# A change to a kernel

A Trainium2 kernel in raw Bass. Each change is traced through the code before it is run; then its result is given, and at the end why.

## The inputs

From the reference program:

~~~python
kernel_name = 'mk_decoder_preln_d1_seqx_r4_0e5453'
~~~

The reference program's inputs, by name, type and shape:

~~~text
x: float32 [8, 512, 256]
ctx_1024: float32 [8, 512, 256]
L0_attn_W_A: float32 [16, 256]
L0_attn_W_V: float32 [256, 256]
L0_attn_W_O: float32 [256, 256]
L0_attn_b_O: float32 [256]
L0_xattn_WK: float32 [256, 256]
L0_xattn_WV: float32 [256, 256]
L0_xattn_WQ: float32 [256, 256]
L0_ffn_router_w: float32 [256, 16]
L0_ffn_wg_r: float32 [16, 256, 64]
L0_ffn_wu_r: float32 [16, 256, 64]
L0_ffn_wd_r: float32 [16, 64, 256]
L0_ffn_wg_s: float32 [2, 256, 128]
L0_ffn_wu_s: float32 [2, 256, 128]
L0_ffn_wd_s: float32 [2, 128, 256]
~~~

## The kernel

This version passes the check below. Parts that the changes do not touch are left out, as marked.

~~~python
from contextlib import ExitStack
import concourse.bass as bass
from concourse import mybir
P = 128
ALU = mybir.AluOpType
ACT = mybir.ActivationFunctionType
AX = mybir.AxisListType
F32 = mybir.dt.float32
F16 = mybir.dt.float16
BF16 = mybir.dt.bfloat16
U32 = mybir.dt.uint32
I32 = mybir.dt.int32
B, S, E = 8, 512, 256
H, D = 16, 16
NE, MR = 16, 64
C = S // P
K2 = E // P
# ... lines 18 to 24 left out
SLOTS = 3
X_H = 256.0
X_W = 64.0
X_Z = 4096.0
X_V = 16.0
X_MIX = 64.0
# ... lines 31 to 34 left out
X_MID = 16.0
TURNED = ["mix.0", "mix.1", "combT", "h2.0", "h2.1", "pt0", "pt1", "pt2", "pt3", "h3.0", "h3.1", "h1.0", "h1.1", "none"]
SCORE = ["z", "g0", "g1", "g2", "s0", "s1", "g3", "s2", "g4", "s3", "g5", "g6", "g7", "g8", "g9", "none"]
# ... lines 38 to 45 stand in the diff
        self.sem, self.per_round, self.before = sem, per_round, before
    def at(self, n, count):
        return n * self.per_round + (count + self.before)
class Banks:
    def __init__(self, order, banks, ready, taken):
# ... lines 51 to 54 left out
        self.ready, self.taken = Signal(ready, n, n), Signal(taken, n, n)
    def bank(self, use):
        return self.banks[self.order.index(use) % 2]
    def is_ready(self, it, use):
        return self.ready.at(it, self.order.index(use) + 1)
    def was_ready(self, it, use):
        return self.ready.at(it, self.order.index(use) + 1 - len(self.order))
    def is_taken(self, it, use):
        return self.taken.at(it, self.order.index(use) + 1)
    def is_free(self, it, use):
        return self.taken.at(it, self.order.index(use) - 1)
    def reach(self, eng, signal, it, use=None):
        key = (id(eng), signal is self.ready)
        at = self.reached.get(key, 0)
        to = len(self.order) if use is None else self.order.index(use)
        if to > at:
            eng.wait_ge(signal.sem, signal.at(it, at))
            eng.sem_inc(signal.sem, to - at)
        self.reached[key] = 0 if use is None else to + 1
    def fill(self, pe, it, use):
        self.reach(pe, self.ready, it, use)
        pe.wait_ge(self.taken.sem, self.is_free(it, use))
    def take(self, dve, it, use):
        self.reach(dve, self.taken, it, use)
    def begin(self, eng, signal, use):
        eng.sem_inc(signal.sem, self.order.index(use))
        self.reached[(id(eng), signal is self.ready)] = self.order.index(use)
def three_passes(pe, out, stationary, moving, start, stop, **kw):
    pe.matmul(out, stationary[0], moving[0], start=start, stop=False, **kw)
    pe.matmul(out, stationary[0], moving[1], start=False, stop=False, **kw)
    return pe.matmul(out, stationary[1], moving[0], start=False, stop=stop, **kw)
def decoder_layer(nc, x, ctxT, wa, wv, wo, bo, wq, wk, wvx, rw, gu_s, wd_s, gu_r, wd_r, out):
    with ExitStack() as ctx:
        def sb(name, shape, dt=F32):
            return ctx.enter_context(nc.sbuf_tensor(name, shape, dt))
        def bank(name, shape=(P, 512), dt=F32):
            return ctx.enter_context(nc.psum_tensor(name, list(shape), dt))
        def sem(name):
            return ctx.enter_context(nc.semaphore(name))
        def sig(name, per_batch, before=0):
# ... lines 95 to 102 left out
        w_r = sb("w_r", [P, 2, K2, NE], F16)
# ... lines 104 to 115 left out
        x_bo = sb("x_bo", [P, C, E])
# ... lines 117 to 127 left out
        cT_in = sb("cT_in", [P, K2, S])
# ... lines 129 to 133 left out
        x_res = sb("x_res", [P, C, E])
# ... lines 135 to 145 left out
        h3T = sb("h3T", [P, 2, K2, S], F16)
        logit = sb("logit", [P, C, NE])
# ... lines 148 to 164 left out
        mid = sb("mid", [P, 2, SLOTS, S], F16)
# ... lines 166 to 184 left out
        pieces = [(n, slice(None), slice(None)) for n in range(names.index("gu_r"))]
        pieces += [(names.index("gu_r"), slice(k, k + 1), slice(at, at + NR // 2))
                   for k in range(K2) for at in range(0, NR, NR // 2)]
        pieces += [(names.index("wd_r"), slice(at, at + PAIRS // 2), slice(None)) for at in range(0, PAIRS, PAIRS // 2)]
        borrowed = {"gu_s": (x_out, 0), "wd_s": (h3, 0), "wo": (h3, 2), "wvx": (x_res, 0)}
        stage = sb("stage", [P, sum(k * n for name, _, _, k, n in loads if name not in borrowed)])
        staged, at = {}, 0
        for name, _, _, k, n in loads:
            if name in borrowed:
                buffer, c = borrowed[name]
                flat = buffer[:, c:c + k * n // E].rearrange("p c e -> p (c e)")
            else:
                flat = stage[:, at:at + k * n]
# ... lines 198 to 212 stand in the diff
        wide = bank("wide", [P, 2, 512])
        comb_dram = nc.dram_tensor("comb_scratch", [NE, S], F32, kind="Internal").ap()
        q_dram = nc.dram_tensor("q_scratch", [B, P, 2 * K2 * S], F16, kind="Internal").ap()
        v_dram = nc.dram_tensor("v_scratch", [B, P, 2 * C * E], F16, kind="Internal").ap()
        z_dram = nc.dram_tensor("z_scratch", [B, 2 * H, ZROW], F16, kind="Internal").ap()
# ... lines 218 to 222 left out
        qk_lo = sem("qk_lo")
        const_made = sem("const_made")
        pads_stored = sem("pads_stored")
# ... lines 226 to 232 stand in the diff
        toep_loaded = sig("toep_loaded", 32)
        y_stored = sig("y_stored", 16, 16)
        stats_done = [sig(f"stats_done{n}", 1) for n in range(3)]
# ... lines 236 to 240 left out
        c_hi = sig("c_hi", K2)
        c_split = sig("c_split", K2)
        ctx_ready = sig("ctx_ready", UNITS)
        ctx_hi = sig("ctx_hi", UNITS)
        ctx_taken = sig("ctx_taken", UNITS)
# ... lines 246 to 277 left out
        def hold(eng, signal, value):
            eng.wait_ge(signal.sem, value)
            eng.sem_inc(held[eng.engine], 1)
        def backwards(row):
            return row.rearrange("p (c t) -> p c t", t=P)[:, :, ::-1]
        def parts(t, *index):
            return [t[(slice(None), a, *index)] for a in range(2)]
        def iterations(eng, iteration, start=1):
            if start <= 0:
# ... lines 287 to 293 stand in the diff
            iteration(B + 1, False, False, True, False)
        def context_unit(n, u, half):
            if u < K2:
                return pairs[n][0][:, half, u], X_Q / X_QK
            return (pairs[n][1][:, half, 2 * (u - K2):2 * (u - K2) + 2].rearrange("p c e -> p (c e)"), X_VX / X_W)
        block = ctx.enter_context(nc.Block())
        @block.sync
        def _(sp):
            def load_x(b):
                sp.wait_ge(h_ready[0].sem, h_ready[0].at(b, 0))
                sp.wait_ge(x_biased.sem, x_biased.at(b, 0))
# ... lines 305 to 318 stand in the diff
            load_x(0)
            for n, (name, src, _, _, _) in enumerate(loads):
                sp.dma_start(staged[name], src.rearrange("(k p) n -> p k n", p=P)).then_inc(w_loaded[n], 16)
                if name == "wk":
                    load_context(0)
                    sp.dma_start(b_o[:], bo.partition_broadcast(P)).then_inc(bo_loaded, 16)
                if name == "wo":
                    sp.wait_ge(const_made, 1)
                    sp.dma_start(z_dram.rearrange("b r s -> (b r) s")[:, 0:PAD].rearrange("(n p) s -> p n s", p=P),
# ... lines 328 to 334 stand in the diff
                                 z_parts[:]).then_inc(z_stored.sem, 16)
                if d:
                    sp.wait_ge(turned.taken.sem, turned.is_taken(it, "combT"))
                    sp.dma_start(comb_dram, combT[:]).then_inc(comb_stored.sem, 16)
                    sp.wait_ge(comb_stored.sem, comb_stored.at(it - 2, 16))
                    for at in range(0, PAIRS, PAIRS // 2):
                        for g in range(2):
                            rows_of = bass.AP(comb_dram.tensor, comb_dram.offset + (2 * at + g) * S,
                                              [[0, MR], [2 * S, PAIRS // 2], [1, S]])
                            sp.dma_start(comb_rows[MR * g:MR * g + MR, at:at + PAIRS // 2], rows_of)\
                                .then_inc(comb_loaded[2 * at // PAIRS].sem, 16)
                if f and m and not d:
                    load_context(5)
                if f:
                    sp.wait_ge(z_stored.sem, z_stored.at(it, 16))
                    if not m:
                        sp.wait_ge(pads_stored, 16)
                    if m:
                        sp.wait_ge(mix_ready.sem, mix_ready.at(it - 1, 2))
                    for a in range(2):
                        src = z_dram[it, a * H:(a + 1) * H, PAD - P + 1:ZROW]
                        skewed = bass.AP(src.tensor, src.offset, [[1, P], [ZROW, H], [1, S]])
                        sp.dma_start(toep[:, a], skewed).then_inc(toep_loaded.sem, 16)
                if f and not m:
                    load_context(2)
                    load_context(3)
                    store_context(1)
                    load_context(4)
                if n and m:
# ... lines 364 to 376 stand in the diff
                    sp.wait_ge(y_taken.sem, y_taken.at(it - 2, 1))
                    sp.dma_start(out[it - 2].rearrange("(c p) e -> p c e", p=P), x_out[:]).then_inc(y_stored.sem, 16)
            iteration(0, True, False, False, True)
            iteration(1, True, True, False, True)
            sp.wait_ge(w_lo, len(pieces))
            iterations(sp, iteration, 2)
            sp.wait_ge(y_stored.sem, y_stored.at(B, 0))
        @block.gpsimd
        def _(pool):
# ... lines 386 to 389 left out
            pool.iota(expert_no_i[:], pattern=[[1, NE]], base=0, channel_multiplier=0).then_inc(const_made, 1)
# ... lines 391 to 401 left out
            def reciprocal_deviation(b, n):
                hold(pool, aggr_done[n], aggr_done[n].at(b, 1))
                pool.tensor_scalar(var_eps[n][:], mean_var[n][:, :, 1], EPS, X_H ** -2, ALU.add,
                                   ALU.mult).then_inc(eps_added[n].sem, 1)
                pool.wait_ge(eps_added[n].sem, eps_added[n].at(b, 1))
                pool.tensor_tensor(rstd[n][:], var_eps[n][:], minus_half[:], ALU.pow).then_inc(rstd_done[n].sem, 1)
            def part_mid(b, j):
                pool.wait_ge(mid_hi.sem, mid_hi.at(b, j + 1))
                pool.tensor_tensor(mid[:, 1, j % SLOTS], gated[:, j % SLOTS], mid[:, 0, j % SLOTS],
                                   ALU.subtract).then_inc(mid_split.sem, 1)
            def add_bias(b):
                pool.wait_ge(bo_loaded, 16)
                for c in range(C):
                    last = pool.tensor_tensor(x_bo[:, c], x_in[:, c], b_o[:], ALU.add)
                last.then_inc(x_biased.sem, 1)
# ... lines 417 to 425 stand in the diff
                if f and not d:
                    part_context_columns(2 * m)
                if f:
                    if m:
                        pool.wait_ge(z_stored.sem, z_stored.at(it, 0))
                    hold(pool, score.taken, score.is_taken(it, "z"))
                    pool.tensor_scalar(z_norm[:], z_exp[:], z_rsum[:], X_Z, ALU.mult, ALU.mult)\
                        .then_inc(z_scaled.sem, 1)
                    hold(pool, z_scaled, z_scaled.at(it, 1))
                    pool.tensor_copy(z_parts[:, 0], z_norm[:]).then_inc(z_scaled.sem, 1)
                    pool.wait_ge(z_scaled.sem, z_scaled.at(it, 2))
                    pool.tensor_tensor(z_parts[:, 1], z_norm[:], z_parts[:, 0], ALU.subtract).then_inc(z_split.sem, 1)
                if d:
                    pool.wait_ge(h_ready[2].sem, h_ready[2].at(it - 2, 1))
                    hold(pool, y_stored, y_stored.at(it - 2, 0))
                    pool.tensor_copy(x_out[:], x_res[:]).then_inc(x_kept.sem, 1)
                if d:
                    part_mid(it - 2, 0)
                if first:
                    part_context_columns(3)
                if m:
                    reciprocal_deviation(it - 1, 1)
                if f and m:
                    pool.wait_ge(rows.taken.sem, rows.is_taken(it, "o2"))
                    add_bias(it)
                for j in range(MID):
                    if d and j:
# ... lines 453 to 463 stand in the diff
        @block.scalar
        def _(act):
            act.sem_inc(mix_taken.sem, 2)
            act.sem_inc(y_stored.sem, 16)
            def part_weights(some):
                for i in some:
# ... lines 470 to 472 left out
                    act.activation(dst[:, 0, k, at], staged[name][:, k, at], ACT.Copy, scale=X_W).then_inc(w_hi, 1)
            def part_product():
                for k in range(K2):
                    act.wait_ge(qk_product, k + 1)
                    act.activation(w_qk[:, 0, k], wide[:, k, 0:E], ACT.Copy,
                                   scale=X_QK / (X_W * X_W * 16)).then_inc(qk_hi, 1)
            def part_turned(it, b, dst, hi, use, scale=1.0, reverse=False):
                for k in range(K2):
                    act.wait_ge(turned.ready.sem, turned.is_ready(it, f"{use}.{k}"))
                    src = turned.bank(f"{use}.{k}")[:]
                    act.activation(dst[:, 0, k], backwards(src) if reverse else src, ACT.Copy,
                                   scale=scale).then_inc(hi.sem, 1)
            def take_mix(b, g):
                act.wait_ge(mix_ready.sem, mix_ready.at(b, g + 1))
                act.activation(mix[:, :, P * g:P * g + P].rearrange("p c (h d) -> p h c d", d=D),
                               wide[:, g].rearrange("p (h c d) -> p h c d", c=C, d=D),
                               ACT.Copy, scale=X_MIX / (X_Z * X_V)).then_inc(mix_taken.sem, 1)
            def part_values(it, b, c):
                act.wait_ge(rows.ready.sem, rows.is_ready(it, f"v{c}"))
# ... lines 492 to 505 stand in the diff
                    act.activation(dst, wide[:, u % 2], ACT.Copy, scale=scale).then_inc(ctx_hi.sem, 1)
            def exp_scores(it, b, c):
                act.wait_ge(score_maxed.sem, score_maxed.at(b, c + 1))
                n = P * (c + 1)
                act.activation(prob[:, c % 2, 0:n], score.bank(f"s{c}")[:, 0:n], ACT.Exp, bias=s_bias[:, c:c + 1],
                               scale=1 / (X_Q * X_H), accum_out=s_sum[:, c:c + 1]).then_inc(prob_ready.sem, 1)
            def part_prob(it, b, c):
                act.wait_ge(turned.ready.sem, turned.is_ready(it, f"pt{c}"))
                n = P * (c + 1)
                act.activation(probT[:, 0, c % 2, 0:n], turned.bank(f"pt{c}")[:, 0:n], ACT.Copy,
                               scale=X_P).then_inc(probT_hi.sem, 1)
            def tanh(it, b, j):
                act.wait_ge(mid_split.sem, mid_split.at(b, j + 1 - SLOTS))
                act.wait_ge(score.ready.sem, score.is_ready(it, f"g{j}"))
                act.activation(gated[:, j % SLOTS], score.bank(f"g{j}")[:], ACT.Tanh,
                               scale=0.5 / (X_H * X_W)).then_inc(tanh_done.sem, 1)
# ... lines 522 to 528 stand in the diff
                    part_weights(range(12, 14))
                    part_context(1, (2, 3))
                    part_weights(range(14, len(pieces)))
                if f:
                    act.wait_ge(z_maxed.sem, z_maxed.at(it, 2))
                    act.activation(z_exp[:], backwards(score.bank("z")[0:H, :]), ACT.Exp, bias=z_bias[:],
                                   scale=D ** -0.5 / (X_H * X_W), accum_out=z_sum[:]).then_inc(z_exped.sem, 1)
                if first:
                    part_context_columns(3)
# ... lines 538 to 547 left out
                if first:
                    act.wait_ge(ctx_stored[1], 32)
# ... lines 550 to 553 left out
                if f and not m:
                    part_context_columns(1)
                    part_weights(range(MIDDLE, 10))
                    part_context(0, (0, 1))
# ... lines 558 to 568 stand in the diff
                    part_context_columns(4)
                if m:
                    part_turned(it, it - 1, h2T, h2T_hi, "h2")
                    exp_scores(it, it - 1, 0)
# ... lines 573 to 580 stand in the diff
                            exp_scores(it, it - 1, j - 1)
# ... lines 582 to 589 stand in the diff
                    part_mid(it - 2, MID - 1)
                if n:
                    part_turned(it, it + 1, h1T, h1T_hi, "h1", reverse=True)
                if f and not m:
                    part_context_columns(2)
# ... lines 595 to 598 left out
            part_context_columns(0)
            iteration(0, True, False, False, True)
            iterations(act, iteration)
        @block.vector
        def _(dve):
            turned.begin(dve, turned.taken, "h1.0")
            for banks in (score, rows):
                dve.sem_inc(banks.taken.sem, len(banks.order))
# ... lines 607 to 609 left out
            def part_weights(some):
                for i in some:
# ... lines 612 to 614 left out
                    dve.scalar_tensor_tensor(dst[:, 1, k, at], staged[name][:, k, at], X_W, dst[:, 0, k, at],
                                             ALU.mult, ALU.subtract).then_inc(w_lo, 1)
            def part_product():
                for k in range(K2):
                    dve.wait_ge(qk_hi, k + 1)
                    dve.scalar_tensor_tensor(w_qk[:, 1, k], wide[:, k, 0:E], X_QK / (X_W * X_W * 16), w_qk[:, 0, k],
                                             ALU.mult, ALU.subtract).then_inc(qk_lo, 1)
            def statistics(n, src, blocks):
                for c in blocks:
                    last = dve.bn_stats(stats[n][:, c], src[:, c])
                return last
# ... lines 626 to 631 left out
            def normalise(b, it, n, src, dst, first=False):
                if not first:
                    dve.wait_ge(turned.ready.sem, turned.was_ready(it, f"h{n + 1}.1"))
# ... lines 635 to 639 left out
            def part_turned(it, b, dst, hi, use, reverse=False):
                for k in range(K2):
# ... lines 642 to 644 left out
                    dve.tensor_tensor(dst[:, 1, k], backwards(src) if reverse else src, dst[:, 0, k],
                                      ALU.subtract).then_inc(turned.taken.sem, 1)
            def part_values(it, b, c):
                rows.take(dve, it, f"v{c}")
                dve.wait_ge(val_hi.sem, val_hi.at(b, c // 2 + 1))
                dve.scalar_tensor_tensor(val[:, 1, c:c + 2].rearrange("p c e -> p (c e)"), rows.bank(f"v{c}")[:],
                                         X_V / (X_H * X_W), val[:, 0, c:c + 2].rearrange("p c e -> p (c e)"),
                                         ALU.mult, ALU.subtract).then_inc(rows.taken.sem, 1)
            def part_context(n, units):
                for u in units:
                    dve.wait_ge(ctx_hi.sem, ctx_hi.at(n, u + 1))
                    hi, scale = context_unit(n, u, 0)
                    lo, _ = context_unit(n, u, 1)
                    dve.scalar_tensor_tensor(lo, wide[:, u % 2], scale, hi, ALU.mult,
                                             ALU.subtract).then_inc(ctx_taken.sem, 1)
            def score_max(it, b, c):
                score.take(dve, it, f"s{c}")
                dve.wait_ge(score.ready.sem, score.is_ready(it, f"s{c}"))
                dve.reduce_max(s_nmax[:, c:c + 1], score.bank(f"s{c}")[:, 0:P * (c + 1)], AX.X,
                               negate=True).then_inc(row_max.sem, 1)
                dve.wait_ge(row_max.sem, row_max.at(b, c + 1))
                dve.tensor_scalar(s_bias[:, c:c + 1], s_nmax[:, c:c + 1], 1 / (X_Q * X_H), None,
                                  ALU.mult).then_inc(score_maxed.sem, 1)
            def score_sum(it, b, c):
                dve.wait_ge(prob_ready.sem, prob_ready.at(b, c + 1))
                dve.tensor_scalar(s_scaled[:, c:c + 1], s_sum[:, c:c + 1], X_P * X_VX, None,
                                  ALU.mult).then_inc(prob_scaled.sem, 1)
                dve.wait_ge(prob_scaled.sem, prob_scaled.at(b, c + 1))
                dve.reciprocal(s_rsum[:, c:c + 1], s_scaled[:, c:c + 1]).then_inc(score.taken.sem, 1)
            def part_prob(it, b, c):
# ... lines 675 to 677 left out
                dve.scalar_tensor_tensor(probT[:, 1, c % 2, 0:n], turned.bank(f"pt{c}")[:, 0:n], X_P,
                                         probT[:, 0, c % 2, 0:n], ALU.mult, ALU.subtract).then_inc(turned.taken.sem, 1)
            def attended(it, c):
                rows.take(dve, it, f"p{c}")
                dve.wait_ge(score.taken.sem, score.is_taken(it, f"s{c}"))
                dve.wait_ge(rows.ready.sem, rows.is_ready(it, f"p{c}"))
                dve.scalar_tensor_tensor(x_res[:, c], rows.bank(f"p{c}")[:, 0:E], s_rsum[:, c:c + 1], x_res[:, c],
                                         ALU.mult, ALU.add).then_inc(rows.taken.sem, 1)
            def gate(it, b, j):
# ... lines 687 to 690 left out
                dve.scalar_tensor_tensor(to, to, 1.0, score.bank(f"g{j}")[:], ALU.add,
                                         ALU.mult).then_inc(score.taken.sem, 1)
                dve.wait_ge(score.taken.sem, score.is_taken(it, f"g{j}"))
                if j >= NSH:
                    loaded = comb_loaded[2 * (j - NSH) // PAIRS]
                    dve.wait_ge(loaded.sem, loaded.at(b, 32))
                    dve.tensor_tensor(to, to, comb_rows[:, j - NSH], ALU.mult).then_inc(opened.sem, 1)
                    dve.wait_ge(opened.sem, opened.at(b, j - NSH + 1))
                dve.wait_ge(rows.ready.sem, rows.is_ready(it, f"u{j}"))
                dve.scalar_tensor_tensor(to, to, X_MID / (2 * (X_H * X_W) ** 2), rows.bank(f"u{j}")[:], ALU.mult,
                                         ALU.mult).then_inc(rows.taken.sem, 1)
                dve.wait_ge(rows.taken.sem, rows.is_taken(it, f"u{j}"))
                dve.sem_inc(gated_done.sem, 1)
            def route(it, b):
                rows.take(dve, it, "logit")
                dve.wait_ge(rows.ready.sem, rows.is_ready(it, "logit"))
                dve.tensor_scalar(logit[:], rows.bank("logit")[:, 0:C * NE].rearrange("p (c e) -> p c e", c=C),
                                  1 / (X_H * X_W), None, ALU.mult).then_inc(rows.taken.sem, 1)
# ... lines 709 to 721 left out
            def weigh(b):
# ... lines 723 to 726 left out
                dve.scalar_tensor_tensor(w_den[:], l_sum[:], 1e-9, w_one[:], ALU.mult, ALU.add).then_inc(weighed.sem, 1)
# ... lines 728 to 730 left out
                dve.tensor_tensor(w_2[:], w_1[:], e2[:], ALU.mult).then_inc(weighed.sem, 1)
                dve.wait_ge(weighed.sem, weighed.at(b, 6))
                for c in range(C):
                    dve.tensor_scalar(comb1[:, c], expert_no[:], top_f[:, c, 0:1], w_1[:, c:c + 1],
                                      ALU.is_equal, ALU.mult)
                    last = dve.tensor_scalar(comb2[:, c], expert_no[:], top_f[:, c, 1:2], w_2[:, c:c + 1],
                                             ALU.is_equal, ALU.mult)
# ... lines 738 to 740 left out
            def take_comb(it):
                turned.take(dve, it, "combT")
                dve.wait_ge(turned.ready.sem, turned.is_ready(it, "combT"))
                dve.tensor_copy(combT[:], turned.bank("combT")[0:NE, :]).then_inc(turned.taken.sem, 1)
# ... lines 745 to 751 stand in the diff
                    part_weights(range(12, 14))
                    part_context(1, (2, 3))
                    part_weights(range(14, len(pieces)))
                if f:
                    score.take(dve, it, "z")
                    dve.wait_ge(score.ready.sem, score.is_ready(it, "z"))
                    dve.reduce_max(z_nmax[:], score.bank("z")[0:H, :], AX.X, negate=True).then_inc(z_maxed.sem, 1)
                    dve.wait_ge(z_maxed.sem, z_maxed.at(it, 1))
                    dve.tensor_scalar(z_bias[:], z_nmax[:], D ** -0.5 / (X_H * X_W), None,
                                      ALU.mult).then_inc(z_maxed.sem, 1)
                if d:
                    route(it, it - 2)
                    if not m:
                        score.take(dve, it, "g0")
                        rows.take(dve, it, "u0")
                if f:
                    dve.wait_ge(z_exped.sem, z_exped.at(it, 1))
                    dve.reciprocal(z_rsum[:], z_sum[:]).then_inc(score.taken.sem, 1)
# ... lines 770 to 777 left out
                if f and not m:
# ... lines 779 to 782 left out
                    part_context(0, (0, 1))
                    part_weights(range(10, 11))
                    part_context(0, (2, 3))
                    part_weights(range(11, 12))
                if d and m:
                    take_comb(it)
                if d:
                    gate(it, it - 2, 0)
# ... lines 791 to 808 stand in the diff
                    part_context(2, (0, 1))
                if m:
                    normalise(it - 1, it, 1, x_res, h2)
                if first:
                    part_context(2, (2, 3))
                if d:
# ... lines 815 to 823 stand in the diff
                    if m:
                        at = j - AHEAD
                        if not d and at < C:
# ... lines 827 to 829 left out
                        if 0 <= at - 2 < C - 1:
                            hold(dve, rows.taken, rows.is_taken(it, f"p{at - 2}"))
                            statistics(2, x_res, [at - 2])
                        if d and at < C:
                            part_prob(it, it - 1, at)
                        if j - 1 < C:
                            score_max(it, it - 1, j - 1)
                            score_sum(it, it - 1, j - 1)
# ... lines 838 to 874 left out
        def _(pe):
            turned.begin(pe, turned.ready, "h1.0")
            for banks in (score, rows):
                pe.sem_inc(banks.ready.sem, len(banks.order))
            pe.wait_ge(const_made, 9)
            def turn(it, use, src):
                for k in range(K2):
# ... lines 882 to 885 left out
                    last.then_inc(turned.ready.sem, 1)
            def project(it, use, src, w):
# ... lines 888 to 893 left out
                last.then_inc(rows.ready.sem, 1)
            def context(n, units):
                if 0 in units:
                    pe.wait_ge(c_split.sem, c_split.at(n, K2))
                for u in units:
                    if ctx_taken.at(n, u - 1) > 0:
                        pe.wait_ge(ctx_taken.sem, ctx_taken.at(n, u - 1))
                    for c in range(2):
                        for k in range(K2):
                            if u < K2:
                                if c:
                                    continue
                                last = three_passes(pe, wide[:, u], parts(w_qk, k, slice(P * u, P * u + P)),
                                                    parts(cTs[n % 2], k, slice(None)), start=(k == 0),
                                                    stop=(k == K2 - 1))
                            else:
                                at = P * (2 * (u - K2) + c)
                                last = three_passes(pe, wide[:, u % 2, E * c:E * c + E],
                                                    parts(cTs[n % 2], k, slice(at, at + P)),
                                                    parts(w_vx, k, slice(None)), start=(k == 0), stop=(k == K2 - 1))
                    last.then_inc(ctx_ready.sem, 1)
            def toeplitz(it, b, g):
                if g == 0:
                    pe.wait_ge(toep_loaded.sem, toep_loaded.at(b, 32))
                    pe.wait_ge(rows.taken.sem, rows.is_taken(it - 1, "v2"))
# ... lines 919 to 927 left out
            def scores(it, c):
# ... lines 929 to 934 left out
                pe.matmul(to[:, n - P:n], ident16[:], future[:], start=False, stop=True,
                          skip_group_check=True).then_inc(score.ready.sem, 1)
            def turn_probs(it, b, c):
# ... lines 938 to 942 left out
                last.then_inc(turned.ready.sem, 1)
            def attend(it, c):
                rows.fill(pe, it, f"p{c}")
                pe.wait_ge(turned.taken.sem, turned.is_taken(it, f"pt{c}"))
# ... lines 947 to 949 left out
                last.then_inc(rows.ready.sem, 1)
            def gate_up(it, j):
                for at, banks, use in ((0, score, f"g{j}"), (P, rows, f"u{j}")):
                    banks.fill(pe, it, use)
                    for k in range(K2):
                        last = three_passes(pe, banks.bank(use)[:],
                                            parts(w_gu, k, slice(2 * P * j + at, 2 * P * j + at + P)),
                                            parts(h3T, k, slice(None)), start=(k == 0), stop=(k == K2 - 1))
                    last.then_inc(banks.ready.sem, 1)
            def turn_comb(it):
                turned.fill(pe, it, "combT")
                pe.wait_ge(weighed.sem, weighed.at(it - 2, 8))
                for c in range(C):
                    last = pe.transpose(turned.bank("combT")[0:NE, P * c:P * c + P], comb[:, c], ident[:])
                last.then_inc(turned.ready.sem, 1)
            def down(b, j):
                pe.wait_ge(mid_split.sem, mid_split.at(b, j + 1))
                for c in range(C):
                    last = three_passes(pe, wide[:, c // 2, E * (c % 2):E * (c % 2) + E],
                                        parts(mid, j % SLOTS, slice(P * c, P * c + P)), parts(w_d, j, slice(None)),
# ... lines 970 to 984 stand in the diff
                    score.fill(pe, it, "z")
                    pe.wait_ge(turned.taken.sem, turned.is_taken(it - 1, "h1.1"))
                    for k in range(K2):
                        last = three_passes(pe, score.bank("z")[0:H, :], parts(w_a, k, slice(None)),
# ... lines 989 to 995 stand in the diff
                    project(it, "v0", h1T, w_v)
                if m:
                    pe.wait_ge(mix_taken.sem, mix_taken.at(it - 1, 2))
# ... lines 999 to 1001 left out
                if f and not m:
                    context(0, range(UNITS))
# ... lines 1004 to 1007 left out
                if m:
                    pe.wait_ge(turned.taken.sem, turned.is_taken(it, "mix.1"))
                    project(it, "o0", mixT, w_o)
# ... lines 1011 to 1019 stand in the diff
                if d and not m:
                    pe.wait_ge(y_taken.sem, y_taken.at(it - 2, 0))
                    down(it - 2, 0)
                if first:
                    context(2, range(UNITS))
# ... lines 1025 to 1029 left out
                if m:
                    pe.wait_ge(ctx_loaded.sem, ctx_loaded.at(it - 1, 0))
                    if first:
                        pe.wait_ge(ctx_taken.sem, ctx_taken.at(0, UNITS))
                    pe.wait_ge(turned.taken.sem, turned.is_taken(it, "h2.1"))
# ... lines 1035 to 1065 left out
                if f and not m:
                    context(1, range(UNITS))
                for banks in (turned, score, rows):
                    banks.reach(pe, banks.ready, it)
            pe.wait_ge(h_ready[0].sem, h_ready[0].at(0, 1))
            turn(-1, "h1", h1)
            turned.reach(pe, turned.ready, -1)
            pe.wait_ge(w_lo, EARLY)
            for n in range(K2):
                for k in range(K2):
                    last = three_passes(pe, wide[:, n, 0:E], parts(w_q, k, slice(P * n, P * n + P)),
                                        parts(w_k, k, slice(None)), start=(k == 0), stop=(k == K2 - 1))
                last.then_inc(qk_product, 1)
            pe.wait_ge(w_lo, MIDDLE)
            pe.wait_ge(qk_lo, 2)
# ... lines 1081 to 1087 stand in the diff
            iteration(B + 1, False, False, True, False)
def kernel(x, ctx_1024, L0_attn_W_A, L0_attn_W_V, L0_attn_W_O, L0_attn_b_O, L0_xattn_WK, L0_xattn_WV,
           L0_xattn_WQ, L0_ffn_router_w, L0_ffn_wg_r, L0_ffn_wu_r, L0_ffn_wd_r, L0_ffn_wg_s, L0_ffn_wu_s,
# ... lines 1091 to 1098 left out
    arrays = {
        "x": np.asarray(x),
        "ctxT": np.ascontiguousarray(np.transpose(np.asarray(ctx_1024), (0, 2, 1))),
# ... lines 1102 to 1121 left out
~~~

## The check

Each version is built for the chip and then run in the instruction-level simulator with its race detector on. The run must end, and the outputs must be finite and agree with the reference within bounds. A version can fail by a data race, a semaphore race, a deadlock, NaN or inf, wrong values, a read of memory that it has not written, or a refusal by the build. The simulator fills memory that was never written with NaN and refuses most reads of bytes that still belong to an earlier tile.

## Change 1, to the kernel above

~~~diff
--- before.py
+++ after.py
@@ -38,8 +38,9 @@
 ROWS = (["logit", "v0", "v2", "u0", "o0", "o2", "u1", "u2", "u3", "u4", "p0", "u5", "p1", "u6", "p2", "u7"]
         + ["p3", "u8", "u9", "none"])
 AHEAD = 3
-CONTEXT_AT = {3: (3, (0, 1)), 4: (3, (2, 3)), 5: (4, (0, 1)), 6: (4, (2, 3)), 7: (5, (0, 1, 2, 3)),
-              8: (6, (0, 1, 2, 3)), 9: (7, (0, 1, 2, 3))}
+CONTEXT_AT = {4: (3, (0, 1)), 5: (3, (2, 3)), 6: (4, (0, 1)), 7: (4, (2, 3)), 8: (5, (0, 1, 2, 3))}
+SAME_PAIR = {5: 2, 6: 4, 7: 6}
+CONTEXT_IN = {2: 6, 3: 7}
 UNITS = 4
 class Signal:
     def __init__(self, sem, per_round, before=0):
@@ -198,15 +199,16 @@
                 at += k * n
             staged[name] = flat.rearrange("p (k n) -> p k n", k=k)
         comb_rows = stage[:, 0:PAIRS * S].rearrange("p (q s) -> p q s", q=PAIRS)
-        cT_ins = [cT_in[:], mid[:].rearrange("p a j s -> p (a j s)").bitcast(F32)[:, 0:K2 * S]
+        cT_ins = 4 * [cT_in[:], mid[:].rearrange("p a j s -> p (a j s)").bitcast(F32)[:, 0:K2 * S]
                   .rearrange("p (k s) -> p k s", k=K2)]
+        cT_ins[7] = cT_in[:]
         cTs = [cT[:], w_q_k[:].rearrange("p w a k e -> p (w a k e)").rearrange("p (a k s) -> p a k s", a=2, k=K2)]
         pairs = [(qT[:], vx[:]), (mixT[:], probT[:].rearrange("p a n (k e) -> p a (n k) e", e=E))]
         for n in range(3):
             q_v = [stage[:, 1024 * (2 * n + i):1024 * (2 * n + i + 1)].bitcast(F16) for i in range(2)]
             pairs.append((q_v[0].rearrange("p (a k s) -> p a k s", a=2, k=K2),
                           q_v[1].rearrange("p (a c e) -> p a c e", a=2, c=C)))
-        pairs += pairs[2:5]
+        pairs += [pairs[2], pairs[4], pairs[4]]
         turned = Banks(TURNED, [bank(f"turned{k}") for k in range(2)], sem("turned_ready"), sem("turned_taken"))
         score = Banks(SCORE, [bank(f"score{k}") for k in range(2)], sem("score_ready"), sem("score_taken"))
         rows = Banks(ROWS, [bank(f"rows{k}") for k in range(2)], sem("rows_ready"), sem("rows_taken"))
@@ -226,7 +228,7 @@
         bo_loaded = sem("bo_loaded")
         held = {eng.engine: sem(f"held_{n}") for n, eng in (("dve", nc.vector), ("pool", nc.gpsimd))}
         x_loaded = sig("x_loaded", 16)
-        c_loaded = [sem(f"c_loaded{n}") for n in range(2)]
+        c_loaded = [sem(f"c_loaded{n}") for n in range(B)]
         ctx_stored = [sem(f"ctx_stored{n}") for n in range(B)]
         ctx_loaded = sig("ctx_loaded", 32)
         z_stored = sig("z_stored", 16)
@@ -287,7 +289,9 @@
                 iteration(0, True, False, False, True)
             if start <= 1:
                 iteration(1, True, True, False, True)
-            with eng.Fori(2, B - 1) as it:
+            for it, c in CONTEXT_IN.items():
+                iteration(it, True, True, True, True, c)
+            with eng.Fori(2 + len(CONTEXT_IN), B - 1) as it:
                 iteration(it, True, True, True, True)
             iteration(B - 1, True, True, True, False)
             iteration(B, False, True, True, False)
@@ -305,14 +309,16 @@
                 sp.dma_start(x_in[:], x[b].rearrange("(c p) e -> p c e", p=P)).then_inc(x_loaded.sem, 16)
             def load_context(n):
                 if n >= 2:
-                    sp.wait_ge(c_split.sem, c_split.at(n - 2, K2))
-                sp.dma_start(cT_ins[n % 2], ctxT[n].rearrange("(k p) s -> p k s", p=P)).then_inc(c_loaded[n % 2], 16)
+                    sp.wait_ge(c_split.sem, c_split.at(n - 2 if n < B - 1 else n - 1, K2))
+                sp.dma_start(cT_ins[n], ctxT[n].rearrange("(k p) s -> p k s", p=P)).then_inc(c_loaded[n], 16)
             def store_context(n):
                 sp.wait_ge(ctx_taken.sem, ctx_taken.at(n, UNITS))
                 for dram, buf, inner in ((q_dram, pairs[n][0], "p a k s -> p (a k s)"),
                                          (v_dram, pairs[n][1], "p a c e -> p (a c e)")):
                     sp.dma_start(dram[n], buf.rearrange(inner)).then_inc(ctx_stored[n], 16)
             def fetch_context(it, b):
+                if isinstance(b, int):
+                    sp.wait_ge(ctx_stored[b], 32)
                 sp.wait_ge(rows.ready.sem, rows.is_ready(it, "p3"))
                 sp.dma_start(qT[:].rearrange("p a k s -> p (a k s)"), q_dram[b]).then_inc(ctx_loaded.sem, 16)
                 sp.dma_start(vx[:].rearrange("p a c e -> p (a c e)"), v_dram[b]).then_inc(ctx_loaded.sem, 16)
@@ -328,7 +334,7 @@
                                  zeros16[:]).then_inc(pads_stored, 16)
             load_context(1)
             load_x(1)
-            def iteration(it, f, m, d, n):
+            def iteration(it, f, m, d, n, c=None):
                 if f:
                     sp.wait_ge(z_split.sem, z_split.at(it, 1))
                     sp.dma_start(z_dram[it, :, PAD:ZROW].rearrange("(a h) s -> h a s", a=2),
@@ -364,13 +370,14 @@
                     load_x(it + 1)
                 if f and m and not d:
                     store_context(2)
+                    store_context(3)
                     load_context(6)
-                    store_context(3)
-                    load_context(7)
-                    for k in range(4, B):
-                        store_context(k)
-                    for k in range(1, B):
-                        sp.wait_ge(ctx_stored[k], 32)
+                    store_context(4)
+                    store_context(5)
+                if c is not None:
+                    store_context(c)
+                    if c + 1 < B:
+                        load_context(c + 1)
                 if f and m:
                     fetch_context(it, it)
                 if d:
@@ -417,9 +424,9 @@
             def part_context_columns(n):
                 for k in range(K2):
                     pool.wait_ge(c_hi.sem, c_hi.at(n, k + 1))
-                    pool.tensor_tensor(cTs[n % 2][:, 1, k], cT_ins[n % 2][:, k], cTs[n % 2][:, 0, k],
+                    pool.tensor_tensor(cTs[n % 2][:, 1, k], cT_ins[n][:, k], cTs[n % 2][:, 0, k],
                                        ALU.subtract).then_inc(c_split.sem, 1)
-            def iteration(it, f, m, d, n):
+            def iteration(it, f, m, d, n, c=None):
                 first = f and m and not d
                 if f and not m:
                     add_bias(it)
@@ -453,11 +460,13 @@
                         part_mid(it - 2, j)
                     if f and not m and j == 2:
                         part_context_columns(1)
-                    if first and j in (0, 2, 7, 9):
-                        part_context_columns({0: 4, 2: 5, 7: 6, 9: 7}[j])
+                    if first and j in (0, 2):
+                        part_context_columns(4 + j // 2)
+                    if c is not None and j == 0:
+                        part_context_columns(c)
                     if n and j == (4 if d else 5 if m else 1):
                         reciprocal_deviation(it + 1, 0)
-                    if m and j == (8 if first else 5):
+                    if m and j == (8 if first else 6):
                         reciprocal_deviation(it - 1, 2)
             reciprocal_deviation(0, 0)
             iterations(pool, iteration, 0)
@@ -492,14 +501,14 @@
                 act.activation(val[:, 0, c:c + 2].rearrange("p c e -> p (c e)"), rows.bank(f"v{c}")[:], ACT.Copy,
                                scale=X_V / (X_H * X_W)).then_inc(val_hi.sem, 1)
             def part_context_columns(n):
-                act.wait_ge(c_loaded[n % 2], 16 * (n // 2 + 1))
+                act.wait_ge(c_loaded[n], 16)
                 if n >= 2:
                     act.wait_ge(ctx_ready.sem, ctx_ready.at(n - 2, UNITS))
                 for k in range(K2):
-                    act.activation(cTs[n % 2][:, 0, k], cT_ins[n % 2][:, k], ACT.Copy).then_inc(c_hi.sem, 1)
+                    act.activation(cTs[n % 2][:, 0, k], cT_ins[n][:, k], ACT.Copy).then_inc(c_hi.sem, 1)
             def part_context(n, units):
-                if n >= 5 and 0 in units:
-                    act.wait_ge(ctx_stored[n - 3], 32)
+                if n in SAME_PAIR and 0 in units:
+                    act.wait_ge(ctx_stored[SAME_PAIR[n]], 32)
                 for u in units:
                     act.wait_ge(ctx_ready.sem, ctx_ready.at(n, u + 1))
                     dst, scale = context_unit(n, u, 0)
@@ -522,7 +531,7 @@
             def part_mid(b, j):
                 act.wait_ge(gated_done.sem, gated_done.at(b, j + 1))
                 act.activation(mid[:, 0, j % SLOTS], gated[:, j % SLOTS], ACT.Copy).then_inc(mid_hi.sem, 1)
-            def iteration(it, f, m, d, n):
+            def iteration(it, f, m, d, n, c=None):
                 first = f and m and not d
                 if first:
                     part_context(1, (0, 1))
@@ -558,11 +567,15 @@
                     part_weights(range(10, 11))
                     part_context(0, (2, 3))
                     part_weights(range(11, 12))
+                if c is not None:
+                    part_context_columns(c)
                 for j in range(AHEAD):
+                    if c is not None and j == 1:
+                        part_context(c, range(UNITS))
                     if d:
-                        tanh(it, it - 2, j)
                         if j:
                             part_mid(it - 2, j - 1)
+                        tanh(it, it - 2, j)
                 if first:
                     act.wait_ge(w_lo, len(pieces))
                     part_context(2, range(UNITS))
@@ -573,8 +586,8 @@
                     exp_scores(it, it - 1, 1)
                 for j in range(AHEAD, MID):
                     if d:
+                        part_mid(it - 2, j - 1)
                         tanh(it, it - 2, j)
-                        part_mid(it - 2, j - 1)
                     if m and j < C + AHEAD:
                         part_prob(it, it - 1, j - AHEAD)
                         if j - 1 < C:
@@ -582,8 +595,8 @@
                     if first and j in CONTEXT_AT:
                         k, units = CONTEXT_AT[j]
                         part_context(k, units)
-                        if units[-1] == UNITS - 1 and k + 2 < B:
-                            part_context_columns(k + 2)
+                        if (k, units[-1]) == (3, UNITS - 1):
+                            part_context_columns(5)
                 if m:
                     part_turned(it, it - 1, h3T, h3T_hi, "h3")
                 if d:
@@ -745,7 +758,7 @@
             def x_statistics(b):
                 dve.wait_ge(x_loaded.sem, x_loaded.at(b, 16))
                 aggregate(b, 0, statistics(0, x_in, range(C)))
-            def iteration(it, f, m, d, n):
+            def iteration(it, f, m, d, n, c=None):
                 first = f and m and not d
                 if first:
                     part_context(1, (0, 1))
@@ -791,18 +804,20 @@
                 if m:
                     dve.wait_ge(x_biased.sem, x_biased.at(it - 1, 1))
                     dve.wait_ge(x_kept.sem, x_kept.at(it - 2, 1))
-                    for c in range(0, C, 2):
-                        rows.take(dve, it, f"o{c}")
-                        dve.wait_ge(rows.ready.sem, rows.is_ready(it, f"o{c}"))
-                        dve.scalar_tensor_tensor(x_res[:, c:c + 2],
-                                                 rows.bank(f"o{c}")[:].rearrange("p (c e) -> p c e", c=2),
-                                                 1 / (X_MIX * X_W), x_bo[:, c:c + 2], ALU.mult,
+                    for k in range(0, C, 2):
+                        rows.take(dve, it, f"o{k}")
+                        dve.wait_ge(rows.ready.sem, rows.is_ready(it, f"o{k}"))
+                        dve.scalar_tensor_tensor(x_res[:, k:k + 2],
+                                                 rows.bank(f"o{k}")[:].rearrange("p (c e) -> p c e", c=2),
+                                                 1 / (X_MIX * X_W), x_bo[:, k:k + 2], ALU.mult,
                                                  ALU.add).then_inc(rows.taken.sem, 1)
-                        hold(dve, rows.taken, rows.is_taken(it, f"o{c}"))
-                        last = statistics(1, x_res, range(c, c + 2))
+                        hold(dve, rows.taken, rows.is_taken(it, f"o{k}"))
+                        last = statistics(1, x_res, range(k, k + 2))
                     aggregate(it - 1, 1, last)
                 if d and not m:
                     take_comb(it)
+                if c is not None:
+                    part_context(c, range(UNITS))
                 if d:
                     gate(it, it - 2, 1)
                 if first:
@@ -815,9 +830,10 @@
                     gate(it, it - 2, 2)
                 if m:
                     part_turned(it, it - 1, h2T, h2T_hi, "h2")
-                    for c in range(2):
-                        score_max(it, it - 1, c)
-                        score_sum(it, it - 1, c)
+                    for k in range(2):
+                        score_max(it, it - 1, k)
+                    for k in range(2):
+                        score_sum(it, it - 1, k)
                 for j in range(AHEAD, MID):
                     if d:
                         gate(it, it - 2, j)
@@ -970,15 +986,15 @@
                                         start=(j == 0 and c % 2 == 0), stop=(j == MID - 1), skip_group_check=True)
                 if j == MID - 1:
                     last.then_inc(y_ready.sem, 1)
-            def iteration(it, f, m, d, n):
+            def iteration(it, f, m, d, n, c=None):
                 first = f and m and not d
                 if d:
                     rows.fill(pe, it, "logit")
                     pe.wait_ge(turned.taken.sem, turned.is_taken(it - 1, "h3.1"))
-                    for c in range(C):
+                    for q in range(C):
                         for k in range(K2):
-                            last = three_passes(pe, rows.bank("logit")[:, NE * c:NE * c + NE],
-                                                parts(h3T, k, slice(P * c, P * c + P)), parts(w_r, k, slice(None)),
+                            last = three_passes(pe, rows.bank("logit")[:, NE * q:NE * q + NE],
+                                                parts(h3T, k, slice(P * q, P * q + P)), parts(w_r, k, slice(None)),
                                                 start=(k == 0), stop=(k == K2 - 1))
                     last.then_inc(rows.ready.sem, 1)
                 if f:
@@ -989,7 +1005,7 @@
                                             parts(h1T, k, slice(None)), start=(k == 0), stop=(k == K2 - 1))
                     last.then_inc(score.ready.sem, 1)
                 if m:
-                    pe.wait_ge(ctx_taken.sem, ctx_taken.at(1 if first else B - 1, UNITS))
+                    pe.wait_ge(ctx_taken.sem, ctx_taken.at(1 if first else 5 if c == 6 else 6 if c == 7 else B - 1, UNITS))
                     toeplitz(it, it - 1, 0)
                     toeplitz(it, it - 1, 1)
                 if f:
@@ -1011,9 +1027,13 @@
                     project(it, "o2", mixT, w_o)
                 if d and not m:
                     turn_comb(it)
+                if c is not None:
+                    context(c, range(UNITS))
                 if d:
                     gate_up(it, 1)
                 if d and m:
+                    if c is not None:
+                        pe.wait_ge(ctx_taken.sem, ctx_taken.at(c, UNITS))
                     down(it - 2, 0)
                 if d:
                     gate_up(it, 2)
@@ -1081,7 +1101,9 @@
             iteration(0, True, False, False, True)
             iteration(1, True, True, False, True)
             pe.wait_ge(w_lo, len(pieces))
-            with pe.Fori(2, B - 1) as it:
+            for it, c in CONTEXT_IN.items():
+                iteration(it, True, True, True, True, c)
+            with pe.Fori(2 + len(CONTEXT_IN), B - 1) as it:
                 iteration(it, True, True, True, True)
             iteration(B - 1, True, True, True, False)
             iteration(B, False, True, True, False)
~~~

### Trace

1. The diff, hunk by hunk.
 - Tables: `CONTEXT_AT` now covers contexts 3 to 5. `SAME_PAIR` is {5:2, 6:4, 7:6} and `CONTEXT_IN` is {2:6, 3:7}.
 - Buffers: `cT_ins` grows to 8 entries with `cT_ins[7] = cT_in[:]`. `pairs` 5, 6 and 7 become stage pairs 2, 4 and 4.
 - `c_loaded` becomes one semaphore per context.
 - `iterations`: trips 2 and 3 are unrolled with `c`, and the loop starts at 4. The PE's own driver does the same.
 - SP: `load_context`, `fetch_context` and the order of stores change. Stores and loads for `c` are added, and the all-`ctx_stored` wait is removed.
 - Pool: columns 4 and 5 are split in trip 1, and columns `c` at `j == 0`. One `reciprocal_deviation` moves from 5 to 6.
 - ACT: per-context waits; `part_mid` moves before `tanh`; `part_context_columns(c)` comes before the short loop and `part_context(c, ...)` at `j == 1`.
 - DVE: loop variables are renamed, `part_context(c, ...)` goes before gate 1, and both score maxima precede both sums.
 - PE: `context(c, ...)` before `gate_up(it, 1)`, a new `ctx_taken` wait before `down`, and a changed `ctx_taken` wait at the toeplitz step.

2. Stage regions. `pairs[2]`, `[3]` and `[4]` take stage columns 0:2048, 2048:4096 and 4096:6144. Gates run to g9 and `gate` uses `comb_rows[:, j - NSH]`. The definition of `PAIRS` is left out; 16 experts taken two at a time give 8, so `comb_rows` would span 0:4096. Contexts 6 and 7, made while `comb_rows` is live, sit at 4096:6144, outside it. `mid` is live from trip 2 too, and `cT_ins[6]` and `cT_ins[7]` are both `cT_in`, not the `mid` alias. The relocation is consistent.

3. Is `cT_in` reloaded too early? For n=6 the wait is `c_split.at(4, 2)` = 10, which Pool meets after its subtract for context 4. For n=7, `n - 1` gives `c_split.at(6, 2)` = 14. Both loads follow the last Pool read of the same buffer. ACT's read comes before Pool's through `c_hi`.

4. Does the removed wait on every `ctx_stored[k]` leave stores loose? Stores 3 and 5 read stage 0:4096, and trip 2 loads `comb_rows` there, with no direct wait on `ctx_stored[3]` or `[5]` before it. SP does first wait on `comb_stored`, whose 16-partition DMA comes after those stores. The Trainium skill's DMA page says a semaphore increment is strongly ordered after every earlier write from its SDMA engine, across its queues. It also says a 16- or 128-partition transfer uses 16 engines. On the chip those full counts cover the earlier stores, so their reads are over. Whether the race detector credits that is not shown. The fetch of batch 5 inside the loop is alike: no direct wait on `ctx_stored[5]`, but ACT's wait on `ctx_stored[6]` comes earlier. This remains a lesser suspicion.

5. Now the new work of trip 2 (it=2, c=6, f, m and d all true), engine by engine. Pool's printed order is:
 - `z_norm` and `z_parts`;
 - the `x_out` copy;
 - `if d: part_mid(it - 2, 0)`;
 - `reciprocal_deviation(it - 1, 1)`;
 - `add_bias(it)`;
 - then the loop, where j=0 skips `part_mid` and runs `part_context_columns(6)`.
 So Pool splits context 6 only after `part_mid(0, 0)` has passed `pool.wait_ge(mid_hi.sem, mid_hi.at(b, j + 1))`.

6. Who raises `mid_hi`? Among the printed lines only ACT's `part_mid`, with `act.activation(mid[:, 0, ...]).then_inc(mid_hi.sem, 1)`. Batch 0 is first gated in trip 2, since `d` is false in trips 0 and 1. The declaration of `mid_hi` is left out, but the wait guards Pool's read of `mid[:, 0, 0]`, and no printed line primes it. The printed ACT primings are `mix_taken` by 2 and `y_stored` by 16. Pool therefore needs ACT's `part_mid(0, 0)`.

7. Where does ACT issue that call in trip 2? The new short loop reads:
 - before it: `part_context_columns(6)`, which raises `c_hi`;
 - j=0: `tanh(2, 0, 0)` only;
 - j=1: first `part_context(6, range(UNITS))`, then `part_mid(0, 0)`, then `tanh(2, 0, 1)`.
 ACT's queue is strict FIFO in the skill's account, and a wait holds what follows it. `part_mid(0, 0)` thus comes behind all four units of context 6.

8. What does ACT's `part_context(6, ...)` wait on? `ctx_stored[4]` reaches 32 from trip 1's store. Next is `ctx_ready.at(6, 1)` = 6*4 + 1 = 25. Contexts 0 to 5 give 24, so the 25th must come from the PE's `context(6, ...)`.

9. What does the PE wait on there? With 0 in `units`, `pe.wait_ge(c_split.sem, c_split.at(n, K2))` is 6*2 + 2 = 14. Contexts 0 to 5 raise 12. The last two come only from Pool's `part_context_columns(6)`, which stands behind Pool's `part_mid(0, 0)`.

10. The ring: ACT's `part_mid(0, 0)` is behind ACT's wait for `ctx_ready` 25; that needs the PE past `c_split` 14; that needs Pool's columns 6; those are behind Pool's wait for `mid_hi` 1; that needs ACT's `part_mid(0, 0)`. Could another engine break it? DVE's `part_context(6, ...)` only consumes `ctx_hi`, and its gate 0, which precedes that, supplies `gated_done` without helping ACT past its earlier wait. SP waits in `store_context(6)` for `ctx_taken`, further downstream. Nothing does.

11. Does the ring rest on timing? No: each link is program order on one queue or a semaphore count with one producer. The old code ran contexts 6 and 7 in trip 1, where `d` is false and Pool issues no `part_mid`, so the ring is new.

12. Remaining places, briefly. The `CONTEXT_AT` shift in trip 1 also drives DVE and PE lines that are left out, so their pairing is not judged. The PE's wait before `down(it - 2, 0)` guards `wide` against DVE's reads of context 6 and is sound once reached. On DVE `score_sum` now follows both maxima; it needs `prob_ready`, which depends on ACT's exp of each block, and those need only the maxima.

13. Weighing: the ring in trip 2 is certain on every schedule. The indirect store ordering of step 4 is at most a possible race report, covered by strongly ordered increments. The forecast is a hang in trip 2, with ACT, Pool and PE each waiting on the next.

Verdict before the run: it deadlocks (chance of passing: 4 in 100).

### Result

The version deadlocked.

~~~text
DeadlockException: Deadlock detected!
simulate(): machine quiescent with 16 timeline(s) still parked — deadlock:
  core 0 I-134: parked on SemWait { wait: SyncWait { sync_type: semaphore, id: 163, ant_name: Some("x_biased"), wait_mode: sem_ge_imm, wait_value: Some(4), wait_reg: None }, receive_overhead_ns: 0 }
  core 0 I-1955: parked on SemWait { wait: SyncWait { sync_type: semaphore, id: 167, ant_name: Some("ctx_hi"), wait_mode: sem_ge_imm, wait_value: Some(25), wait_reg: None }, receive_overhead_ns: 7 }
  core 0 I-402: parked on SemWait { wait: SyncWait { sync_type: semaphore, id: 198, ant_name: Some("mid_hi"), wait_mode: sem_ge_imm, wait_value: Some(1), wait_reg: None }, receive_overhead_ns: 35 }
  core 0 I-4694: parked on SemWait { wait: SyncWait { sync_type: semaphore, id: 165, ant_name: Some("c_split"), wait_mode: sem_ge_imm, wait_value: Some(14), wait_reg: None }, receive_overhead_ns: 12 }
  core 0 I-909: parked on SemWait { wait: SyncWait { sync_type: semaphore, id: 166, ant_name: Some("ctx_ready"), wait_mode: sem_ge_imm, wait_value: Some(25), wait_reg: None }, receive_overhead_ns: 8 }
[cut]
~~~

## Trying a fix

Step 10's ring: Pool parked on `mid_hi` 1, PE on `c_split` 14, ACT on `ctx_ready` 25, DVE on `ctx_hi` 25. Raising `mid_hi` before ACT's context wait opens it, leaving Pool's order alone. Step 4's unwaited stores 3 and 5 get waits too. The printout is cut.

~~~diff
--- before.py
+++ after.py
@@ -375,4 +375,6 @@
                     store_context(4)
                     store_context(5)
+                    sp.wait_ge(ctx_stored[3], 32)
+                    sp.wait_ge(ctx_stored[5], 32)
                 if c is not None:
                     store_context(c)
@@ -571,9 +573,9 @@
                     part_context_columns(c)
                 for j in range(AHEAD):
+                    if d and j:
+                        part_mid(it - 2, j - 1)
                     if c is not None and j == 1:
                         part_context(c, range(UNITS))
                     if d:
-                        if j:
-                            part_mid(it - 2, j - 1)
                         tanh(it, it - 2, j)
                 if first:
~~~

`part_mid(0, 0)` needs only DVE's gate 0, which precedes DVE's context work, so Pool reaches columns 6 and PE, ACT and DVE follow; trip 3 is alike. The two store waits add no cycle, since both DMAs are already issued. The risk is a race or a second ring in trips 2 and 3 that the early stop hid, perhaps through left-out lines. A pass is somewhat more likely than not. Chance of passing: 72 in 100.

The patched version passed the check.

The run confirms that the patched version ends and passes; it was not run on a chip. The ACT reorder cures the ring, giving up only the start of context 6 or 7 before `part_mid(it - 2, 0)`; Pool's order was another place to mend. The two store waits add more order than step 4 found needed: they restore part of the removed wait and hold `fetch_context(1, 1)` behind stores 3 and 5. Neither hunk was tested alone.

## Why change 1 failed

The deciding rule comes from the code: an in-order engine must not wait for a count whose producer stands behind work that the engine itself still has queued. Before the change contexts 6 and 7 ran in trip 1, where `d` is false and no `part_mid` is issued, so no such wait could meet them. With the skill's FIFO queues for ScalarE and GpSimdE, a chip would hang too (not run).

The trace in hindsight. The decisive stretch was steps 5 to 10, which found the reported ring.

Step 10 is false in "SP waits in `store_context(6)` for `ctx_taken`". `load_x(it + 1)` stands before that store, and the message shows a wait for `x_biased` 4, likely SP's; it needs Pool's `add_bias(2)`. The ring is unaffected.

The result settles step 6's doubt about priming: `mid_hi` was awaited at 1 and never met.

On step 4's store-ordering suspicion: the patched version waits for stores 3 and 5 directly, so its pass does not show whether the race detector would have objected without those waits. Step 2 rested on a guessed `PAIRS`, and step 12 left unseen lines unjudged.

To carry over. When work moves into a loop trip where other stages are active, list each in-order engine's waits in that trip. From each wait, follow its count to the producer and on to the waits queued before that producer, and check that the path never leads back to the wait where it began.
